# A change to a kernel

A Trainium2 kernel in Tile for eight cores. Each change is traced through the code before it is run; then its result is given, and at the end why.

## The inputs

From the reference program:

~~~python
kernel_name = 'mk_adaln_d1_jaxref_r8_544310'
~~~

The reference program's inputs, by name, type and shape, before any split over the cores:

~~~text
L0_attn_hidden_states: bfloat16 [8, 512, 128]
L0_attn_ln1_g: bfloat16 [128]
L0_attn_ln1_b: bfloat16 [128]
L0_attn_ln2_g: bfloat16 [128]
L0_attn_ln2_b: bfloat16 [128]
L0_attn_q_U: bfloat16 [128, 16, 48]
L0_attn_q_V: bfloat16 [16, 48, 8]
L0_attn_q_b: bfloat16 [16, 8]
L0_attn_k_U: bfloat16 [128, 16, 48]
L0_attn_k_V: bfloat16 [16, 48, 8]
L0_attn_k_b: bfloat16 [16, 8]
L0_attn_v_U: bfloat16 [128, 16, 48]
L0_attn_v_V: bfloat16 [16, 48, 8]
L0_attn_v_b: bfloat16 [16, 8]
L0_attn_out_U: bfloat16 [128, 96]
L0_attn_out_V: bfloat16 [96, 128]
L0_attn_out_b: bfloat16 [128]
L0_attn_fc1_U: bfloat16 [128, 64]
L0_attn_fc1_V: bfloat16 [64, 512]
L0_attn_fc1_b: bfloat16 [512]
L0_attn_fc2_U: bfloat16 [512, 64]
L0_attn_fc2_V: bfloat16 [64, 128]
L0_attn_fc2_b: bfloat16 [128]
L0_ffn_norm_weight: bfloat16 [128]
L0_ffn_router_w: bfloat16 [8, 128]
L0_ffn_sw1: bfloat16 [128, 512]
L0_ffn_sb1: bfloat16 [512]
L0_ffn_sw2: bfloat16 [512, 128]
L0_ffn_sb2: bfloat16 [128]
L0_ffn_ew1: bfloat16 [8, 128, 512]
L0_ffn_eb1: bfloat16 [8, 512]
L0_ffn_ew2: bfloat16 [8, 512, 128]
L0_ffn_eb2: bfloat16 [8, 128]
L0_c: bfloat16 [8, 128]
L0_wmod: bfloat16 [128, 768]
~~~

## The kernel

This version passes the check below.

~~~python
import contextlib
from concourse import mybir, bass
F = mybir.dt.float32
B = mybir.dt.bfloat16
R = mybir.dt.float32r
I32 = mybir.dt.int32
A = mybir.ActivationFunctionType
OP = mybir.AluOpType
AX = mybir.AxisListType
CORES = ("core_a", "core_b", "hbm")
NEG = -1.0e30
P = 128
NT = 4
def input_shard_spec():
    return {
        "L0_attn_hidden_states": (CORES, None, None),
        "L0_c": (CORES, None),
    }
def kernel(tc, ins, outs):
    nc = tc.nc
    g = lambda n: ins["L0_" + n]
    with (
        tc.sbuf_pool(name="per", bufs=1) as per,
        tc.sbuf_pool(name="wk", bufs=2) as wk,
        contextlib.ExitStack() as stack,
    ):
        ps0 = tc.psum_pool(name="ps0", bufs=2)
        ps = ps0.__enter__()
        dma = [nc.sync, nc.scalar, nc.gpsimd]
        def T(shape, dt, name):
            return per.tile(shape, dt, name=name)
        ccol = T([P, 1], B, "ccol")
        nc.scalar.dma_start(out=ccol[:], in_=g("c").rearrange("a p -> p a"))
        wmod = T([P, 768], B, "wmod")
        nc.scalar.dma_start(out=wmod[:], in_=g("wmod")[:, :])
        nc.scalar.preload_act_table_set("natural_log_exp_and_others")
        x_bf = T([P, NT, P], B, "x_bf")
        nc.sync.dma_start(out=x_bf[:], in_=g("attn_hidden_states")[0].rearrange("(n p) d -> p n d", p=P))
        U = {}
        V = {}
        for w in "kqv":
            U[w] = T([P, 768], B, "U" + w)
            V[w] = T([P, 6, 8], B, "V" + w)
        ldU = lambda w, e: e.dma_start(out=U[w][:], in_=g("attn_%s_U" % w).rearrange("d h r -> d (h r)"))
        ldV = lambda w, e: e.dma_start(out=V[w][:], in_=g("attn_%s_V" % w).rearrange("h r e -> (h r) e").rearrange("(p j) e -> p j e", j=6))
        ldU("k", nc.sync)
        ldV("k", nc.sync)
        ldU("q", nc.sync)
        ldV("q", nc.sync)
        prmA = T([4, P], B, "prmA")
        for r0, nm in ((0, "attn_k_b"), (1, "attn_q_b")):
            nc.sync.dma_start(out=prmA[r0:r0 + 1, :], in_=g(nm)[:, :].rearrange("h e -> (h e)").rearrange("(a p) -> a p", p=P))
        nc.sync.dma_start(out=prmA[2:3, :], in_=g("attn_ln1_g").rearrange("(a p) -> a p", p=P))
        nc.sync.dma_start(out=prmA[3:4, :], in_=g("attn_ln1_b").rearrange("(a p) -> a p", p=P))
        ldU("v", nc.sync)
        ldV("v", nc.sync)
        outU = T([P, 96], B, "outU")
        nc.sync.dma_start(out=outU[:], in_=g("attn_out_U")[:, :])
        outV = T([96, P], B, "outV")
        nc.sync.dma_start(out=outV[:], in_=g("attn_out_V")[:, :])
        prm = T([64, P], B, "prm")
        r = 0
        rows = {}
        for nm, n in (("attn_v_b", 1), ("attn_ln2_g", 1), ("attn_ln2_b", 1), ("attn_fc1_b", 4), ("ffn_norm_weight", 1),
                      ("ffn_sb1", 4), ("ffn_eb1", 32), ("ffn_router_w", 8)):
            ap = g(nm)
            src = ap[:, :] if len(ap.shape) == 2 else ap
            if len(ap.shape) == 1:
                src = ap.rearrange("(a p) -> a p", p=P)
            elif nm == "ffn_eb1":
                src = ap.rearrange("e (c p) -> (e c) p", p=P)
            elif nm == "attn_v_b":
                src = ap[:, :].rearrange("h e -> (h e)").rearrange("(a p) -> a p", p=P)
            nc.sync.dma_start(out=prm[r:r + n, :], in_=src)
            rows[nm] = r
            r += n
        nrows = r
        brow = T([1, 2, P], B, "brow")
        nc.sync.dma_start(out=brow[:, 0, :], in_=g("attn_out_b").rearrange("(a p) -> a p", a=1))
        nc.sync.dma_start(out=brow[:, 1, :], in_=g("attn_fc2_b").rearrange("(a p) -> a p", a=1))
        f1U = T([P, 64], B, "f1U")
        nc.sync.dma_start(out=f1U[:], in_=g("attn_fc1_U")[:, :])
        f1V = T([64, 512], B, "f1V")
        nc.sync.dma_start(out=f1V[:], in_=g("attn_fc1_V")[:, :])
        f2U = T([P, 4, 64], B, "f2U")
        nc.sync.dma_start(out=f2U[:], in_=g("attn_fc2_U").rearrange("(c p) r -> p c r", p=P))
        f2V = T([64, P], B, "f2V")
        nc.sync.dma_start(out=f2V[:], in_=g("attn_fc2_V")[:, :])
        eb2 = T([9, P], B, "eb2")
        nc.sync.dma_start(out=eb2[0:8, :], in_=g("ffn_eb2")[:, :])
        nc.sync.dma_start(out=eb2[8:9, :], in_=g("ffn_sb2").rearrange("(a p) -> a p", a=1))
        w1 = T([P, 9, 512], B, "w1")
        w2 = T([P, 9, 4, P], B, "w2")
        onesb = T([P, P], B, "onesb")
        nc.vector.memset(onesb[:], 1.0)
        zer = T([P, 512], B, "zer")
        nc.vector.memset(zer[:], 0.0)
        ident = T([P, P], B, "ident")
        nc.gpsimd.affine_select(out=ident[:], in_=onesb[:], compare_op=OP.is_equal, fill=0.0, base=0,
                                pattern=[[-1, P]], channel_multiplier=1)
        hm0 = T([P, 16], B, "hm0")
        hmask = T([P, 16], B, "hmask")
        nc.gpsimd.affine_select(out=hm0[:], in_=onesb[:, 0:16], compare_op=OP.is_ge, fill=0.0, base=0,
                                pattern=[[-8, 16]], channel_multiplier=1)
        nc.gpsimd.affine_select(out=hmask[:], in_=hm0[:], compare_op=OP.is_ge, fill=0.0, base=7,
                                pattern=[[8, 16]], channel_multiplier=-1)
        mA = T([P, P], B, "mA")
        nc.gpsimd.affine_select(out=mA[:], in_=zer[:, 0:P], compare_op=OP.is_ge, fill=NEG, base=0,
                                pattern=[[-1, P]], channel_multiplier=1)
        epsc = T([P, 1], F, "epsc")
        nc.vector.memset(epsc[:], 1e-5)
        kmask = T([P, 4], F, "kmask")
        nc.vector.tensor_reduce(kmask[:], hmask[:].rearrange("p (j hh) -> p hh j", j=4), axis=AX.X, op=OP.add)
        identR = T([P, P], R, "identR")
        nc.vector.tensor_copy(identR[:], ident[:])
        Va = T([P, NT, 16, 9], B, "Va")
        comb = T([P, NT, 9], F, "comb")
        nhalf = T([P, 4], F, "nhalf")
        st = {}
        def act_rsqrt(out, var, n, tag):
            lv = wk.tile([P, n], F, name="lv" + tag)
            nc.scalar.activation(lv[:], var, A.Ln, bias=epsc[:])
            st["exp"] = nc.scalar.activation(out, lv[:], A.Exp, scale=-0.5)
        def pool_rsqrt(out, var, eps, n, tag):
            v = wk.tile([P, n], F, name="prs" + tag)
            nc.gpsimd.tensor_scalar(v[:], var, eps, None, op0=OP.add)
            return nc.gpsimd.tensor_tensor(out, v[:], nhalf[:, 0:n], op=OP.pow)
        ca = wk.tile([P, 1], F, name="ca")
        nc.vector.scalar_tensor_tensor(ca[:], ccol[:], -1.0, ccol[:], op0=OP.mult, op1=OP.max)
        ce = wk.tile([P, 1], F, name="ce")
        nc.scalar.activation(ce[:], ca[:], A.Exp, scale=-1.0)
        cn = wk.tile([P, 1], F, name="cn")
        nc.vector.scalar_tensor_tensor(cn[:], ccol[:], 0.0, ce[:], op0=OP.is_ge, op1=OP.max)
        cd = wk.tile([P, 1], F, name="cd")
        nc.vector.tensor_scalar(cd[:], ce[:], 1.0, None, op0=OP.add)
        nc.vector.tensor_mul(cn[:], cn[:], ccol[:])
        nc.vector.reciprocal(cd[:], cd[:])
        nc.vector.tensor_mul(cn[:], cn[:], cd[:])
        csil = T([P, P], B, "csil")
        nc.vector.tensor_scalar(csil[:], onesb[:], cn[:], None, op0=OP.mult)
        mod = T([P, 6, P], F, "mod")
        warm_ps = ps.tile([P, 512], F, name="dmy", bufs=1)
        def warm(n):
            for _ in range(n):
                nc.tensor.matmul(warm_ps[:], lhsT=onesb[:], rhs=zer[:], start=True, stop=True)
        pe_pro = tc.manual_schedule(engines={mybir.EngineType.PE})
        pe_pro.__enter__()
        warm(5)
        ups = {}
        def fold_t(w):
            ups[w] = ps.tile([P, 768], B, name="ex")
            for j in range(6):
                nc.tensor.transpose(ups[w][:, j * P:(j + 1) * P], U[w][:].rearrange("d (p j) -> d j p", j=6)[:, j, :], ident[:])
        fold_t("k")
        mps = ps.tile([P, 512], F, name="acc")
        nc.tensor.matmul(mps[:, 0:256], lhsT=csil[:], rhs=wmod[:, 0:256], start=True, stop=True)
        fold_t("q")
        warm(3)
        scA = T([P, P], F, "scA")
        nc.vector.tensor_scalar(scA[:], mps[:, P:2 * P], 1.0, None, op0=OP.add)
        nc.scalar.copy(mod[:, 0, :], mps[:, 0:P])
        def stats(src_of, n, tag):
            st = wk.tile([P, n, 6], F, name="st" + tag)
            mv = wk.tile([P, n, 2], F, name="mv" + tag)
            for i in range(n):
                nc.vector.bn_stats(st[:, i, :], src_of(i))
            for i in range(n):
                nc.vector.bn_aggr(mv[:, i, :], st[:, i, :])
            return mv
        bc = lambda t, n=NT: t.unsqueeze(1).to_broadcast([P, n, P])
        mv = stats(lambda i: x_bf[:, i, :], NT, "x")
        rs = wk.tile([P, NT], F, name="rsx")
        act_rsqrt(rs[:], mv[:, :, 1], NT, "x")
        h = T([P, NT, P], F, "h")
        xn = T([P, NT, P], F, "xn")
        n1 = T([P, NT, P], R, "n1")
        for i in range(NT):
            nc.vector.scalar_tensor_tensor(xn[:, i, :], x_bf[:, i, :], mv[:, i, 0:1], scA[:], op0=OP.subtract, op1=OP.mult)
        for i in range(NT):
            nc.vector.scalar_tensor_tensor(h[:, i, :], xn[:, i, :], rs[:, i:i + 1], mod[:, 0, :], op0=OP.mult, op1=OP.add)
        mv = stats(lambda i: h[:, i, :], NT, "h")
        rs = wk.tile([P, NT], F, name="rsh")
        act_rsqrt(rs[:], mv[:, :, 1], NT, "h")
        nmr = wk.tile([P, NT], F, name="nmrh")
        nc.vector.scalar_tensor_tensor(nmr[:], mv[:, :, 0], -1.0, rs[:], op0=OP.mult, op1=OP.mult)
        for i in range(NT):
            if i % 2:
                nc.scalar.activation(n1[:, i, :], h[:, i, :], A.Identity, bias=nmr[:, i:i + 1], scale=rs[:, i:i + 1])
            else:
                nc.vector.tensor_scalar(n1[:, i, :], h[:, i, :], mv[:, i, 0:1], rs[:, i:i + 1], op0=OP.subtract, op1=OP.mult)
        ISQ = 1.0 / (8.0 ** 0.5)
        Wfv = T([P, P], R, "Wfv")
        vbd = {}
        Wf = {}
        for w in "kqv":
            vbd[w] = T([P, 6, 16, 8], B, "vbd" + w)
            nc.gpsimd.tensor_tensor(vbd[w][:], V[w][:].unsqueeze(2).to_broadcast([P, 6, 16, 8]),
                                    hmask[:].unsqueeze(1).unsqueeze(3).to_broadcast([P, 6, 16, 8]), op=OP.mult)
        nc.gpsimd.memset(Va[:, :, :, 8:9], 1.0)
        nc.gpsimd.memset(comb[:], 1.0)
        nc.gpsimd.memset(nhalf[:], -0.5)
        def fold(w):
            vb = vbd[w]
            ut = T([P, 768], B, "ut" + w)
            nc.scalar.copy(ut[:], ups[w][:])
            wps = ps.tile([P, 512], F, name="mx")
            for j in range(6):
                nc.tensor.matmul(wps[:, 0:P], lhsT=ut[:, j * P:(j + 1) * P], rhs=vb[:, j, :, :].rearrange("p h e -> p (h e)"),
                                 start=(j == 0), stop=(j == 5))
            Wf[w] = Wfv if w == "v" else T([P, P], R, "Wf" + w)
            nc.scalar.activation(Wf[w][:], wps[:, 0:P], A.Copy, scale=ISQ if w == "q" else 1.0)
        fold("k")
        fold("q")
        cpa = ps.tile([P, 512], B, name="pv", bufs=1)
        nc.tensor.transpose(cpa[:, 0:4], prmA[:], ident[0:4, 0:4])
        colA = T([P, 4], F, "colA")
        nc.vector.tensor_copy(colA[:], cpa[:, 0:4])
        qbs = T([P, 1], F, "qbs")
        nc.vector.tensor_scalar(qbs[:], colA[:, 1:2], ISQ, None, op0=OP.mult)
        kbm = T([P, 4], F, "kbm")
        nc.vector.tensor_scalar(kbm[:], kmask[:], colA[:, 0:1], None, op0=OP.mult)
        warm(6)
        fold_t("v")
        x1T = T([P, 512], R, "x1T")
        xps = [ps.tile([P, 512], F, name="acc") for _ in range(2)]
        for i in (2, 3, 0, 1):
            nc.tensor.matmul(xps[i // 2][:, (i % 2) * P:(i % 2 + 1) * P], lhsT=n1[:, i, :], rhs=identR[:], start=True, stop=True)
        nc.vector.tensor_scalar(x1T[:, 256:512], xps[1][:, 0:256], colA[:, 2:3], colA[:, 3:4], op0=OP.mult, op1=OP.add)
        nc.scalar.activation(x1T[:, 0:256], xps[0][:, 0:256], A.Identity, bias=colA[:, 3:4], scale=colA[:, 2:3])
        warm(2)
        fold("v")
        warm(1)
        pe_pro.__exit__(None, None, None)
        ps0.__exit__(None, None, None)
        psA = stack.enter_context(tc.psum_pool(name="psA", bufs=1, reuse_waits="tile"))
        psB_cm = tc.psum_pool(name="psB", bufs=1, reuse_waits="tile")
        psB = psB_cm.__enter__()
        def ext(dt=F, w=512):
            return psA.tile([P, w], dt, name="oth", bufs=1)
        def sct():
            return psB.tile([P, 2, 512], F, name="sc", bufs=3)
        QT = T([P, 512], R, "QT")
        KT = T([P, 4, 512], R, "KT")
        kps = sct()
        nc.tensor.matmul(kps[:, 0, :], lhsT=Wf["k"][:], rhs=x1T[:], start=True, stop=True)
        qps = sct()
        nc.tensor.matmul(qps[:, 0, :], lhsT=Wf["q"][:], rhs=x1T[:], start=True, stop=True)
        nc.scalar.activation(KT[:, 0, :], kps[:, 0, :], A.Identity, bias=kbm[:, 0:1], scale=kmask[:, 0:1])
        nc.vector.tensor_scalar(QT[:, 256:512], qps[:, 0, 256:512], qbs[:], None, op0=OP.add)
        KF = T([P, 512], F, "KF")
        nc.vector.tensor_scalar(KF[:], kps[:, 0, :], colA[:, 0:1], None, op0=OP.add)
        for hh in range(1, 4):
            nc.gpsimd.tensor_scalar(KT[:, hh, :], KF[:], kmask[:, hh:hh + 1], None, op0=OP.mult)
        nc.gpsimd.dma_start(out=w1[:, 8, :], in_=g("ffn_sw1")[:, :])
        nc.gpsimd.dma_start(out=w2[:, 8, :, :], in_=g("ffn_sw2").rearrange("(c p) o -> p c o", p=P))
        for e2 in range(4):
            nc.gpsimd.dma_start(out=w1[:, 2 * e2:2 * e2 + 2, :], in_=g("ffn_ew1")[2 * e2:2 * e2 + 2].rearrange("e d h -> d e h"))
            nc.gpsimd.dma_start(out=w2[:, 2 * e2:2 * e2 + 2, :, :], in_=g("ffn_ew2")[2 * e2:2 * e2 + 2].rearrange("e (c p) o -> p e c o", p=P))
        nc.vector.tensor_scalar(QT[:, 0:256], qps[:, 0, 0:256], qbs[:], None, op0=OP.add)
        def make_v():
            vps = ext()
            for i in range(NT):
                nc.tensor.matmul(vps[:, i * P:(i + 1) * P], lhsT=x1T[:, i * P:(i + 1) * P], rhs=Wfv[:], start=True, stop=True)
            nc.vector.tensor_copy(Va[:, :, :, 0:8], vps[:].rearrange("p (n h e) -> p n h e", n=NT, h=16))
        col = T([P, 64], F, "col")
        rw = T([P, 8], B, "rw")
        C = lambda nm, k=0: col[:, rows[nm] + k:rows[nm] + k + 1]
        def columns():
            cps = ext(B, 1024)
            nc.tensor.transpose(cps[:, 0:nrows], prm[0:nrows, :], ident[0:nrows, 0:nrows])
            nc.vector.tensor_copy(col[:, 0:nrows], cps[:, 0:nrows])
            nc.gpsimd.tensor_copy(rw[:], col[:, rows["ffn_router_w"]:rows["ffn_router_w"] + 8])
            vbb = st["vbb"] = T([P, P], B, "vbb")
            nc.gpsimd.tensor_scalar(vbb[:], onesb[:], C("attn_v_b"), 1.0, op0=OP.mult, op1=OP.mult)
        ouT = T([96, P], B, "ouT")
        fT = T([64, 5, P], B, "fT")
        Wo = T([P, P], B, "Wo")
        F1 = T([P, 512], B, "F1")
        F2 = T([P, 4, P], B, "F2")
        brows = T([P, 2, P], F, "brows")
        hb = T([P, NT, P], F, "hb")
        def ffold1():
            tps = ext(B, 1024)
            nc.tensor.transpose(tps[0:96, 0:P], outU[:], ident[:])
            nc.tensor.transpose(tps[0:64, P:2 * P], f1U[:], ident[:])
            for cki in range(4):
                nc.tensor.transpose(tps[0:64, (2 + cki) * P:(3 + cki) * P], f2U[:, cki, :], ident[:])
            nc.vector.tensor_copy(ouT[:], tps[0:96, 0:P])
            nc.vector.tensor_copy(fT[:], tps[0:64, P:6 * P].rearrange("p (a b) -> p a b", b=P))
        def ffold2():
            wps = ext()
            nc.tensor.matmul(wps[:, 0:P], lhsT=ouT[:], rhs=outV[:], start=True, stop=True)
            nc.vector.tensor_copy(Wo[:], wps[:, 0:P])
        def ffold3():
            wps = ext()
            nc.tensor.matmul(wps[:], lhsT=fT[:, 0, :], rhs=f1V[:], start=True, stop=True)
            nc.vector.tensor_copy(F1[:], wps[:])
        def ffold4():
            wps = ext()
            for cki in range(4):
                nc.tensor.matmul(wps[:, cki * P:(cki + 1) * P], lhsT=fT[:, 1 + cki, :], rhs=f2V[:], start=True, stop=True)
            nc.vector.tensor_mul(F2[:], wps[:].rearrange("p (a b) -> p a b", b=P), bc(gate["a"][:]))
        scB = T([P, P], F, "scB")
        xg = T([P, NT, P], F, "xg")
        def scale_w2():
            for e in (8, 0, 1, 2, 3, 4, 5, 6, 7):
                nc.gpsimd.tensor_mul(w2[:, e, :, :], w2[:, e, :, :], bc(gate["b"][:]))
                if e == 8:
                    nc.gpsimd.tensor_mul(eb2[:], eb2[:], gate["b"][0:9, :])
        gate = {}
        def mod_rest():
            mp2 = ext()
            nc.tensor.matmul(mp2[:], lhsT=csil[:], rhs=wmod[:, 256:768], start=True, stop=True)
            nc.vector.tensor_copy(mod[:, 2:6, :], mp2[:].rearrange("p (a b) -> p a b", b=P))
            for nm, i in (("a", 2), ("b", 5)):
                s = T([P, P], F, "gs" + nm)
                nc.gpsimd.tensor_scalar(s[:], mod[:, i, :], 0.0, 2.0, op0=OP.is_ge, op1=OP.mult)
                nc.gpsimd.tensor_scalar(s[:], s[:], -1.0, 1.0, op0=OP.add, op1=OP.mult)
                gt = T([P, P], F, "gate" + nm)
                nc.gpsimd.tensor_mul(gt[:], s[:], mod[:, i, :])
                nc.gpsimd.tensor_scalar(gt[:], gt[:], 0.25, 1.0, op0=OP.max, op1=OP.mult)
                nc.gpsimd.tensor_mul(gt[:], gt[:], s[:])
                gate[nm] = gt
            nc.gpsimd.tensor_scalar(scB[:], mod[:, 4, :], 1.0, 1.0, op0=OP.add, op1=OP.mult)
        def ffold5():
            bps = ext()
            nc.tensor.matmul(bps[:, 0:P], lhsT=st["vbb"][:], rhs=Wo[:], start=True, stop=False, skip_group_check=True)
            nc.tensor.matmul(bps[:, 0:P], lhsT=onesb[0:1, :], rhs=brow[:, 0, :], start=False, stop=True, skip_group_check=True)
            nc.tensor.matmul(bps[:, P:2 * P], lhsT=onesb[0:1, :], rhs=brow[:, 1, :], start=True, stop=True, skip_group_check=True)
            nc.vector.tensor_copy(brows[:], bps[:, 0:2 * P].rearrange("p (a b) -> p a b", b=P))
            nc.gpsimd.tensor_add(hb[:], h[:], bc(brows[:, 0, :]))
            t = T([P, P], F, "gfb")
            nc.gpsimd.tensor_mul(t[:], gate["a"][:], brows[:, 1, :])
            nc.gpsimd.tensor_add(xg[:], x_bf[:], bc(t[:]))
        rj = lambda j: slice(32 * j, 32 * j + 32)
        units = [(3, jp, (hh,)) for hh in range(4) for jp in range(2)]
        units += [(2, jp, (hh,)) for hh in range(4) for jp in range(2)]
        units += [(1, jp, (2 * x, 2 * x + 1)) for x in range(2) for jp in range(2)]
        units += [(0, jp, (0, 1, 2, 3)) for jp in range(2)]
        pTs = {}
        pvt = {}
        def pvtile():
            st["pv"] = psA.tile([P, 512], F, name="pv", bufs=1)
            return st["pv"][:, 0:288].rearrange("p (a h e) -> p a h e", a=2, e=9)
        def warm2(n):
            if 0 in pvt:
                for _ in range(n):
                    nc.tensor.matmul(st["pv"][:, 288:512], lhsT=onesb[:], rhs=zer[:, 0:224], start=True, stop=True, skip_group_check=True)
        def front(u):
            s, jp, hhs = units[u]
            W = (s + 1) * P
            n = len(hhs)
            sc = sct()
            for k, hh in enumerate(hhs):
                for b in range(2):
                    j = 2 * jp + b
                    nc.tensor.matmul(sc[:, b, k * W:(k + 1) * W], lhsT=QT[rj(j), s * P:(s + 1) * P], rhs=KT[rj(j), hh, 0:W],
                                     start=(k == 0), stop=False, skip_group_check=True)
            for k in range(n):
                for b in range(2):
                    nc.tensor.matmul(sc[:, b, (k + 1) * W - P:(k + 1) * W], lhsT=ident[:], rhs=mA[:], start=False, stop=True, skip_group_check=True)
            small = n > 2
            nm = wk.tile([P, 2, n], B if small else F, name="nm%d" % n, bufs=4)
            nc.vector.tensor_reduce(nm[:], sc[:, :, 0:n * W].rearrange("p b (k w) -> p b k w", w=W), axis=AX.X, op=OP.max, negate=True)
            def finish():
                ex = wk.tile([P, 2, n, W], B, name="ex%d" % (n * W), bufs=4)
                if small:
                    for b in range(2):
                        nc.tensor.matmul(sc[:, b, :].rearrange("p (k w) -> p k w", w=W), lhsT=ident[:],
                                         rhs=nm[:, b, :].unsqueeze(2).to_broadcast([P, n, W]), start=False, stop=True, skip_group_check=True)
                    st["exp"] = nc.scalar.activation(ex[:].rearrange("p b n w -> p b (n w)"), sc[:], A.Exp)
                else:
                    for b in range(2):
                        for k in range(n):
                            st["exp"] = nc.scalar.activation(ex[:, b, k, :], sc[:, b, k * W:(k + 1) * W], A.Exp, bias=nm[:, b, k:k + 1])
                pT = wk.tile([P, 2, n, s + 1, P], B, name="pT%d" % (n * W), bufs=6)
                nc.sync.dma_start_transpose(out=pT[:].rearrange("p b n k q -> p (b n k) q"), in_=ex[:].rearrange("p b n w -> p (b n w)"))
                pTs[u] = pT
            return finish
        def back(u):
            s, jp, hhs = units[u]
            G = 0 if s >= 2 else 1
            if G not in pvt:
                pvt[G] = pvtile()
            pT = pTs.pop(u)
            for b in range(2):
                for k, hh in enumerate(hhs):
                    hd = 4 * (2 * jp + b) + hh
                    for kt in range(s + 1):
                        nc.tensor.matmul(pvt[G][:, s % 2, hd, :], lhsT=pT[:, b, k, kt, :], rhs=Va[:, kt, hd, :],
                                         start=(kt == 0), stop=(kt == s), skip_group_check=True)
        def normalise(G):
            ctx = T([P, 2, 16, 8], B, "ctx%d" % G)
            rd = wk.tile([P, 2, 16], F, name="rd")
            nc.vector.reciprocal(rd[:], pvt[G][:, :, :, 8])
            nc.vector.tensor_mul(ctx[:], pvt[G][:, :, :, 0:8], rd[:].unsqueeze(3).to_broadcast([P, 2, 16, 8]))
            return ctx
        G1, G2 = (2, 2), (0, 2)
        fillers = [None, make_v, None, mod_rest, None, columns, None, ffold1, None, ffold2, None, ffold3, None, ffold4, None, ffold5, scale_w2]
        LAG = 6
        with tc.manual_schedule(engines={mybir.EngineType.PE}):
            pend = {}
            for u in range(len(units) + 2):
                late = pend.pop(u - 2, None)
                if late:
                    late()
                if u < len(units):
                    pend[u] = front(u)
                if u - 1 in pend and len(units[u - 1][2]) < 4:
                    pend.pop(u - 1)()
                if u >= LAG and u - LAG < 16:
                    back(u - LAG)
                f = fillers.pop(0) if fillers else None
                if f:
                    f()
        xm = T([P, NT, P], F, "xm")
        x2T = T([P, 512], B, "x2T")
        nT = T([P, 512], B, "nT")
        cbT = T([9, 512], B, "cbT")
        nosync = mybir.DependencyInfo(mybir.DependencyClass.NoSync, mybir.DependencyReason.DATA)
        def mid(G, ctx, oth):
            t0, n = G
            N = n * P
            sl = slice(t0 * P, t0 * P + N)
            tg = slice(t0, t0 + n)
            v2 = lambda t: t.rearrange("p (a b) -> p a b", b=P)
            cp = oth(B, 1024)
            for o in range(n):
                nc.tensor.transpose(cp[:, o * P:(o + 1) * P], ctx[:, o, :, :].rearrange("p h e -> p (h e)"), ident[:])
            cT = wk.tile([P, N], B, name="cT")
            nc.vector.tensor_copy(cT[:], cp[:, 0:N])
            ap = oth()
            for o in range(n):
                nc.tensor.matmul(ap[:, o * P:(o + 1) * P], lhsT=cT[:, o * P:(o + 1) * P], rhs=Wo[:], start=True, stop=True)
            h2 = wk.tile([P, n, P], F, name="h2")
            nc.vector.tensor_add(h2[:], v2(ap[:, 0:N]), hb[:, tg, :])
            mv2 = stats(lambda o: h2[:, o, :], n, "m")
            rs2 = wk.tile([P, n], F, name="rs2")
            if t0 == 2:
                act_rsqrt(rs2[:], mv2[:, :, 1], n, "m")
                po = None
            else:
                po = pool_rsqrt(rs2[:], mv2[:, :, 1], 1e-5, n, "a")
            n2 = wk.tile([P, n, P], B, name="n2")
            for o in range(n):
                nc.vector.tensor_scalar(n2[:, o, :], h2[:, o, :], mv2[:, o, 0:1], rs2[:, o:o + 1], op0=OP.subtract, op1=OP.mult)
            xh = wk.tile([P, n, P], F, name="xh")
            xi = nc.gpsimd.tensor_mul(xh[:], h2[:], bc(gate["a"][:], n))
            if po:
                tc.add_manual_dep(xi.ins, po.ins.name, nosync, reason="the root first")
            nc.gpsimd.tensor_add(xh[:], xh[:], xg[:, tg, :])
            yield
            tp = oth(B, 1024)
            for o in range(n):
                nc.tensor.transpose(tp[:, o * P:(o + 1) * P], n2[:, o, :], ident[:])
            nc.vector.tensor_scalar(x2T[:, sl], tp[:, 0:N], C("attn_ln2_g"), C("attn_ln2_b"), op0=OP.mult, op1=OP.add)
            yield
            gl = wk.tile([P, 4, N], B, name="gl")
            for c2 in range(2):
                hp = psC.tile([P, 512], F, name="ha", bufs=2)
                for c in (2 * c2, 2 * c2 + 1):
                    o = (c % 2) * N
                    nc.tensor.matmul(hp[:, o:o + N], lhsT=F1[:, c * P:(c + 1) * P], rhs=x2T[:, sl], start=True, stop=True)
                for c in (2 * c2, 2 * c2 + 1):
                    o = (c % 2) * N
                    gi = nc.scalar.activation(gl[:, c, :], hp[:, o:o + N], A.Gelu_apprx_tanh, bias=C("attn_fc1_b", c))
                    tc.add_manual_dep(gi.ins, st["exp"].ins.name, nosync, reason="one table load")
            yield
            mp = oth()
            for o in range(n):
                for c in range(4):
                    nc.tensor.matmul(mp[:, o * P:(o + 1) * P], lhsT=gl[:, c, o * P:(o + 1) * P], rhs=F2[:, c, :], start=(c == 0), stop=(c == 3))
            nc.vector.tensor_add(xm[:, tg, :], v2(mp[:, 0:N]), xh[:])
            mv3 = stats(lambda o: xm[:, t0 + o, :], n, "m")
            rs3 = wk.tile([P, n], F, name="rs3")
            pool_rsqrt(rs3[:], mv3[:, :, 1], 1e-5, n, "b")
            h3 = wk.tile([P, n, P], F, name="h3")
            for o in range(n):
                nc.vector.scalar_tensor_tensor(h3[:, o, :], xm[:, t0 + o, :], mv3[:, o, 0:1], scB[:], op0=OP.subtract, op1=OP.mult)
            for o in range(n):
                nc.vector.scalar_tensor_tensor(h3[:, o, :], h3[:, o, :], rs3[:, o:o + 1], mod[:, 3, :], op0=OP.mult, op1=OP.add)
            sq = wk.tile([P, P], F, name="sq")
            ms = wk.tile([P, n], F, name="ms")
            for o in range(n):
                nc.vector.tensor_tensor_reduce(sq[:], h3[:, o, :], h3[:, o, :], 1.0 / 128.0, 1e-8, OP.mult, OP.add, ms[:, o:o + 1])
            rr = wk.tile([P, n], F, name="rr")
            nc.gpsimd.tensor_tensor(rr[:], ms[:], nhalf[:, 0:n], op=OP.pow)
            nn = wk.tile([P, n, P], B, name="nn")
            for o in range(n):
                nc.vector.tensor_scalar(nn[:, o, :], h3[:, o, :], rr[:, o:o + 1], None, op0=OP.mult)
            yield
            tp = oth(B, 1024)
            for o in range(n):
                nc.tensor.transpose(tp[:, o * P:(o + 1) * P], nn[:, o, :], ident[:])
            nc.vector.tensor_scalar(nT[:, sl], tp[:, 0:N], C("ffn_norm_weight"), None, op0=OP.mult)
            yield
            lp = oth()
            for o in range(n):
                nc.tensor.matmul(lp[:, o * 8:o * 8 + 8], lhsT=nT[:, (t0 + o) * P:(t0 + o + 1) * P], rhs=rw[:], start=True, stop=True)
            pr = wk.tile([P, n, 8], F, name="pr")
            nc.scalar.activation(pr[:], lp[:, 0:n * 8].rearrange("p (a b) -> p a b", b=8), A.Tanh, scale=0.5)
            nc.vector.tensor_scalar(pr[:], pr[:], 0.5, 0.5, op0=OP.mult, op1=OP.add)
            m8 = wk.tile([P, n, 8], F, name="m8")
            pm = wk.tile([P, n, 8], F, name="pm")
            for o in range(n):
                nc.vector.max(m8[:, o, :], pr[:, o, :])
                nc.vector.scalar_tensor_tensor(pm[:, o, :], pr[:, o, :], m8[:, o, 1:2], pr[:, o, :], op0=OP.is_ge, op1=OP.mult)
            dn = wk.tile([P, n], F, name="dn")
            nc.vector.tensor_reduce(dn[:], pm[:], axis=AX.X, op=OP.add)
            nc.vector.tensor_scalar(dn[:], dn[:], 1e-6, None, op0=OP.add)
            nc.vector.reciprocal(dn[:], dn[:])
            nc.vector.tensor_mul(comb[:, tg, 0:8], pm[:], dn[:].unsqueeze(2).to_broadcast([P, n, 8]))
            cbb = wk.tile([P, n, 9], B, name="cbb")
            nc.gpsimd.tensor_copy(cbb[:], comb[:, tg, :])
            yield
            tp = oth(B, 1024)
            for o in range(n):
                nc.tensor.transpose(tp[0:9, o * P:(o + 1) * P], cbb[:, o, :], ident[:])
            nc.vector.tensor_copy(cbT[:, sl], tp[0:9, 0:N])
            yield
        acc = T([P, NT, P], F, "moeacc")
        mine = T([P, NT, P], B, "mine")
        seen = set()
        def hidden(e, t0, n):
            N = n * P
            hs = wk.tile([P, 4, 512], B, name="hs", bufs=3)
            bias = lambda c: C("ffn_sb1", c) if e == 8 else C("ffn_eb1", e * 4 + c)
            per_bank = 512 // N
            for c0 in range(0, 4, per_bank):
                if n == 4:
                    act = c0 != 1
                else:
                    act = c0 == 0 or e % 2 == 0
                hp = psC.tile([P, 512], F, name="ha" if act else "hd", bufs=2)
                for c in range(c0, c0 + per_bank):
                    o = (c - c0) * N
                    nc.tensor.matmul(hp[:, o:o + N], lhsT=w1[:, e, c * P:(c + 1) * P], rhs=nT[:, t0 * P:t0 * P + N], start=True, stop=True)
                for c in range(c0, c0 + per_bank):
                    o = (c - c0) * N
                    if act:
                        nc.scalar.activation(hs[:, c, 0:N], hp[:, o:o + N], A.Relu, bias=bias(c))
                    else:
                        nc.vector.tensor_scalar(hs[:, c, 0:N], hp[:, o:o + N], bias(c), 0.0, op0=OP.add, op1=OP.max)
            return hs
        def output(e, t0, n, hs, last=False):
            op_ = psC.tile([P, 512], F, name="acc", bufs=2)
            for o in range(n):
                for c in range(4):
                    nc.tensor.matmul(op_[:, o * P:(o + 1) * P], lhsT=hs[:, c, o * P:(o + 1) * P], rhs=w2[:, e, c, :],
                                     start=(c == 0 and (e != 8 or o == 0)), stop=(c == 3 and e != 8), skip_group_check=(e == 8))
            def combine():
                if e == 8:
                    for o in range(n):
                        nc.tensor.matmul(op_[:, o * P:(o + 1) * P], lhsT=cbT[:, (t0 + o) * P:(t0 + o + 1) * P], rhs=eb2[:], start=False, stop=True, skip_group_check=True)
                prev = acc if t0 in seen else xm
                if e == 8:
                    nc.vector.tensor_add(acc[:, t0:t0 + n, :], op_[:, 0:n * P].rearrange("p (a b) -> p a b", b=P), prev[:, t0:t0 + n, :])
                else:
                    for o in range(n):
                        t = t0 + o
                        fin = last or (last is None and t >= 2)
                        nc.vector.scalar_tensor_tensor((mine if fin else acc)[:, t, :], op_[:, o * P:(o + 1) * P], comb[:, t, e:e + 1],
                                                       (acc if t in seen else xm)[:, t, :], op0=OP.mult, op1=OP.add)
                for o in range(n):
                    seen.add(t0 + o)
            return combine
        with tc.manual_schedule(engines={mybir.EngineType.PE}):
            ctx1 = normalise(0)
            m1 = mid(G1, ctx1, ext)
            next(m1)
            next(m1)
            for u in range(16, len(units)):
                back(u)
            ctx2 = normalise(1)
            psB_cm.__exit__(None, None, None)
            psC = stack.enter_context(tc.psum_pool(name="psC", bufs=2, reuse_waits="tile"))
            next(m1)
            m2 = mid(G2, ctx2, lambda dt=F, w=512: psA.tile([P, w], dt, name="pv", bufs=1))
            next(m2)
            next(m1)
            next(m2)
            next(m2)
            next(m1)
            hs8 = hidden(8, 2, 2)
            next(m1)
            next(m2)
            hs0 = hidden(0, 2, 2)
            cb8 = output(8, 2, 2, hs8)
            hs1 = hidden(1, 2, 2)
            next(m1)
            cb8()
            output(0, 2, 2, hs0)()
            hs2 = hidden(2, 2, 2)
            output(1, 2, 2, hs1)()
            next(m2)
            output(2, 2, 2, hs2)()
            next(m2)
            pend = hidden(3, 0, 4)
            for e in range(3, 8):
                nxt = hidden(e + 1, 0, 4) if e < 7 else hidden(8, 0, 2)
                if e == 4:
                    next(m2)
                output(e, 0, 4, pend, last=None if e == 7 else False)()
                pend = nxt
            for e, e2 in ((8, 0), (0, 1), (1, 2), (2, None)):
                nxt = hidden(e2, 0, 2) if e2 is not None else None
                output(e, 0, 2, pend, last=(e == 2))()
                pend = nxt
        for G in (G1, G2):
            every = T([P, 8, 2 * P], B, "every%d" % G[0])
            with tc.collective(replica_groups=[list(range(8))], shared_outs=[every[:]], sems=1) as cc:
                (recv,) = cc.sems
                cc.remote_dma_broadcast_einops(every[:], mine[:, G[0]:G[0] + 2, :].rearrange("p n d -> p (n d)"), remote_sem=recv, repeat="R p f -> S p R f")
                cc.wait_inc(recv, 16, acquire=[every[:]])
            for o in range(2):
                s0 = (G[0] + o) * P
                (nc.sync, nc.scalar)[o].dma_start(out=outs[0][:, s0:s0 + P, :].rearrange("r p d -> p r d"), in_=every[:, :, o * P:(o + 1) * P])
~~~

## The check

Each version is built for the chip and then run in the instruction-level simulator with its race detector on. The run must end, and the outputs must be finite and agree with the reference within bounds. A version can fail by a data race, a semaphore race, a deadlock, NaN or inf, wrong values, a read of memory that it has not written, or a refusal by the build. The simulator fills memory that was never written with NaN and refuses most reads of bytes that still belong to an earlier tile. Tile gives a tile its slot at its first write; tiles of one tag take their slots in the order in which the code first writes them, while other ready work may be reordered; a deadlock over slots is found when the kernel is built.

## Change 1, to the kernel above

~~~diff
--- before.py
+++ after.py
@@ -397,22 +397,6 @@
             return ctx
         G1, G2 = (2, 2), (0, 2)
         fillers = [None, make_v, None, mod_rest, None, columns, None, ffold1, None, ffold2, None, ffold3, None, ffold4, None, ffold5, scale_w2]
-        LAG = 6
-        with tc.manual_schedule(engines={mybir.EngineType.PE}):
-            pend = {}
-            for u in range(len(units) + 2):
-                late = pend.pop(u - 2, None)
-                if late:
-                    late()
-                if u < len(units):
-                    pend[u] = front(u)
-                if u - 1 in pend and len(units[u - 1][2]) < 4:
-                    pend.pop(u - 1)()
-                if u >= LAG and u - LAG < 16:
-                    back(u - LAG)
-                f = fillers.pop(0) if fillers else None
-                if f:
-                    f()
         xm = T([P, NT, P], F, "xm")
         x2T = T([P, 512], B, "x2T")
         nT = T([P, 512], B, "nT")
@@ -429,6 +413,7 @@
                 nc.tensor.transpose(cp[:, o * P:(o + 1) * P], ctx[:, o, :, :].rearrange("p h e -> p (h e)"), ident[:])
             cT = wk.tile([P, N], B, name="cT")
             nc.vector.tensor_copy(cT[:], cp[:, 0:N])
+            yield
             ap = oth()
             for o in range(n):
                 nc.tensor.matmul(ap[:, o * P:(o + 1) * P], lhsT=cT[:, o * P:(o + 1) * P], rhs=Wo[:], start=True, stop=True)
@@ -526,12 +511,12 @@
             hs = wk.tile([P, 4, 512], B, name="hs", bufs=3)
             bias = lambda c: C("ffn_sb1", c) if e == 8 else C("ffn_eb1", e * 4 + c)
             per_bank = 512 // N
-            for c0 in range(0, 4, per_bank):
+            def step(c0):
                 if n == 4:
                     act = c0 != 1
                 else:
                     act = c0 == 0 or e % 2 == 0
-                hp = psC.tile([P, 512], F, name="ha" if act else "hd", bufs=2)
+                hp = psC.tile([P, 512], F, name="ha" if act else "hd", bufs=2 if act else 1)
                 for c in range(c0, c0 + per_bank):
                     o = (c - c0) * N
                     nc.tensor.matmul(hp[:, o:o + N], lhsT=w1[:, e, c * P:(c + 1) * P], rhs=nT[:, t0 * P:t0 * P + N], start=True, stop=True)
@@ -541,71 +526,92 @@
                         nc.scalar.activation(hs[:, c, 0:N], hp[:, o:o + N], A.Relu, bias=bias(c))
                     else:
                         nc.vector.tensor_scalar(hs[:, c, 0:N], hp[:, o:o + N], bias(c), 0.0, op0=OP.add, op1=OP.max)
-            return hs
-        def output(e, t0, n, hs, last=False):
-            op_ = psC.tile([P, 512], F, name="acc", bufs=2)
-            for o in range(n):
+            return hs, [lambda c0=c0: step(c0) for c0 in range(0, 4, per_bank)]
+        def output(e, t0, n, hs, last=()):
+            box = []
+            def step(o):
+                if not box:
+                    box.append(psC.tile([P, 512], F, name="acc", bufs=3))
+                op_ = box[0][:, o * P:(o + 1) * P]
+                t = t0 + o
                 for c in range(4):
-                    nc.tensor.matmul(op_[:, o * P:(o + 1) * P], lhsT=hs[:, c, o * P:(o + 1) * P], rhs=w2[:, e, c, :],
-                                     start=(c == 0 and (e != 8 or o == 0)), stop=(c == 3 and e != 8), skip_group_check=(e == 8))
-            def combine():
+                    nc.tensor.matmul(op_, lhsT=hs[:, c, o * P:(o + 1) * P], rhs=w2[:, e, c, :], start=(c == 0), stop=(c == 3 and e != 8))
                 if e == 8:
-                    for o in range(n):
-                        nc.tensor.matmul(op_[:, o * P:(o + 1) * P], lhsT=cbT[:, (t0 + o) * P:(t0 + o + 1) * P], rhs=eb2[:], start=False, stop=True, skip_group_check=True)
-                prev = acc if t0 in seen else xm
+                    nc.tensor.matmul(op_, lhsT=cbT[:, t * P:(t + 1) * P], rhs=eb2[:], start=False, stop=True)
+                prev = (acc if t in seen else xm)[:, t, :]
+                dst = (mine if t in last else acc)[:, t, :]
+                seen.add(t)
                 if e == 8:
-                    nc.vector.tensor_add(acc[:, t0:t0 + n, :], op_[:, 0:n * P].rearrange("p (a b) -> p a b", b=P), prev[:, t0:t0 + n, :])
+                    nc.vector.tensor_add(dst, op_, prev)
                 else:
-                    for o in range(n):
-                        t = t0 + o
-                        fin = last or (last is None and t >= 2)
-                        nc.vector.scalar_tensor_tensor((mine if fin else acc)[:, t, :], op_[:, o * P:(o + 1) * P], comb[:, t, e:e + 1],
-                                                       (acc if t in seen else xm)[:, t, :], op0=OP.mult, op1=OP.add)
-                for o in range(n):
-                    seen.add(t0 + o)
-            return combine
+                    nc.vector.scalar_tensor_tensor(dst, op_, comb[:, t, e:e + 1], prev, op0=OP.mult, op1=OP.add)
+            return [lambda o=o: step(o) for o in range(n)]
+        def weave(a, b):
+            steps = [((i + 0.5) / len(a), 0, f) for i, f in enumerate(a)] + [((i + 0.5) / len(b), 1, f) for i, f in enumerate(b)]
+            for _, _, f in sorted(steps, key=lambda x: x[:2]):
+                f()
+        def warm3(n):
+            if n:
+                w = psC.tile([P, 512], F, name="hd", bufs=1)
+                for _ in range(n):
+                    nc.tensor.matmul(w[:], lhsT=onesb[:], rhs=zer[:], start=True, stop=True)
         with tc.manual_schedule(engines={mybir.EngineType.PE}):
-            ctx1 = normalise(0)
-            m1 = mid(G1, ctx1, ext)
-            next(m1)
+            pend = {}
+            backs = list(range(16))
+            hook = {}
+            for u in range(len(units) + 2):
+                late = pend.pop(u - 2, None)
+                if late:
+                    late()
+                if u < len(units):
+                    pend[u] = front(u)
+                if u - 1 in pend and len(units[u - 1][2]) < 4:
+                    pend.pop(u - 1)()
+                want = u - 5 if u < 17 else {17: 13, 18: 15}.get(u, 16)
+                while backs and backs[0] < want:
+                    back(backs.pop(0))
+                if u == 18:
+                    ctx1 = normalise(0)
+                    m1 = mid(G1, ctx1, ext)
+                if u in (19, 20, 21):
+                    next(m1)
+                f = fillers.pop(0) if fillers else None
+                if f:
+                    f()
+            psB_cm.__exit__(None, None, None)
+            psC = stack.enter_context(tc.psum_pool(name="psC", bufs=2, reuse_waits="tile"))
             next(m1)
             for u in range(16, len(units)):
                 back(u)
             ctx2 = normalise(1)
-            psB_cm.__exit__(None, None, None)
-            psC = stack.enter_context(tc.psum_pool(name="psC", bufs=2, reuse_waits="tile"))
-            next(m1)
             m2 = mid(G2, ctx2, lambda dt=F, w=512: psA.tile([P, w], dt, name="pv", bufs=1))
             next(m2)
             next(m1)
             next(m2)
+            warm3(4)
             next(m2)
+            next(m2)
+            warm3(5)
             next(m1)
-            hs8 = hidden(8, 2, 2)
+            h0, s0 = hidden(0, 2, 2)
+            weave(s0, [])
             next(m1)
             next(m2)
-            hs0 = hidden(0, 2, 2)
-            cb8 = output(8, 2, 2, hs8)
-            hs1 = hidden(1, 2, 2)
-            next(m1)
-            cb8()
-            output(0, 2, 2, hs0)()
-            hs2 = hidden(2, 2, 2)
-            output(1, 2, 2, hs1)()
-            next(m2)
-            output(2, 2, 2, hs2)()
-            next(m2)
-            pend = hidden(3, 0, 4)
-            for e in range(3, 8):
-                nxt = hidden(e + 1, 0, 4) if e < 7 else hidden(8, 0, 2)
-                if e == 4:
+            jobs = [(1, 2, 2), (2, 2, 2), (8, 2, 2)] + [(e, 0, 4) for e in range(3, 8)] + [(8, 0, 2), (0, 0, 2), (1, 0, 2), (2, 0, 2)]
+            cur = (0, 2, 2), h0
+            for i, j in enumerate(jobs + [None]):
+                if j == (8, 2, 2):
+                    next(m1)
+                if j == (3, 0, 4):
                     next(m2)
-                output(e, 0, 4, pend, last=None if e == 7 else False)()
-                pend = nxt
-            for e, e2 in ((8, 0), (0, 1), (1, 2), (2, None)):
-                nxt = hidden(e2, 0, 2) if e2 is not None else None
-                output(e, 0, 2, pend, last=(e == 2))()
-                pend = nxt
+                    next(m2)
+                if j == (6, 0, 4):
+                    next(m2)
+                hn, sn = hidden(*j) if j else (None, [])
+                (e, t0, n), hc = cur
+                last = (2, 3) if e == 7 else (0, 1) if j is None else ()
+                weave(sn, output(e, t0, n, hc, last))
+                cur = j, hn
         for G in (G1, G2):
             every = T([P, 8, 2 * P], B, "every%d" % G[0])
             with tc.collective(replica_groups=[list(range(8))], shared_outs=[every[:]], sems=1) as cc:
~~~

### Trace

1. The diff, hunk by hunk.
- Hunk 1 removes the unit loop with `LAG = 6`. It is rebuilt later, inside the last `manual_schedule` block.
- Hunk 2 adds a `yield` in `mid` after `cT`, so `mid` has eight stops instead of seven.
- Hunk 3 turns the bank loop of `hidden` into `step(c0)` closures. The `hd` tag goes from `bufs=2` to 1, and `hidden` returns `hs` and a list.
- Hunk 4 rewrites `output` per token tile with tag `acc` at `bufs=3`, and adds `weave` and `warm3`. The merged loop carries `backs`, `want`, `normalise(0)` at `u == 18` and three `next(m1)`. It closes `psB` after the loop, opens `psC`, and walks a `jobs` list.

2. PSUM space. `psA` has `oth` 1 and `pv` 1, two banks. `psB` has 3 slots of `[P, 2, 512]` fp32, six banks, so eight in all. `psC` now has `ha` 2 + `hd` 1 + `acc` 3 = 6 banks, in place of 2+2+2. `warm3` uses `hd` with the same `bufs=1`. The space closes.

3. Stops of `m1`. They are y1 cT, y2 xh, y3 x2T, y4 gl, y5 nn, y6 nT, y7 cbb, y8 cbT. `len(units)` is 8+8+4+2 = 22, so `u` runs 0..23. `u in (19, 20, 21)` gives y1..y3, which use only `ext`. `psC` is bound before the next `next(m1)`, which is y4 and the first use of `psC`. After that come y5, y6 (before `hidden(0, 2, 2)`, which reads `nT`), y7 (before `output(0,...)`, which reads `comb`), and y8 at `j == (8, 2, 2)`, before the output of expert 8 reads `cbT`. This closes.

4. Stops of `m2`. y1, y2, y3 and y4 come before `warm3(5)`, and y5 before the jobs. y6 and y7 come at `j == (3, 0, 4)`, before `hidden` reads `nT[:, 0:512]` and before `comb` is read. y8 comes at `(6, 0, 4)`, before expert 8 is output for tiles 0 and 1. This closes.

5. Fillers. There are 17 entries, popped one per trip, so `ffold5` is at u=15 and `scale_w2` at u=16. `hb`, `xg`, `gate` and `Wo` are therefore written before `m1` starts at u=19. This closes.

6. `backs` by hand. The line is `want = u - 5 if u < 17 else {17: 13, 18: 15}.get(u, 16)`, and the loop is `while backs and backs[0] < want: back(backs.pop(0))`.
- u=5: want 0, none.
- u=6: want 1, `back(0)`.
- u=14: want 9, `back(8)`.
- u=16: want 11, `back(10)`; 0..10 are done.
- u=17: want 13, `back(11)` and `back(12)`.
- u=18: want 15, `back(13)` and `back(14)`. The comparison is strict, so 15 stays.
- u=19: want 16, `back(15)`.
Every unit popped has its `pTs` entry: `finish` of unit u-1 runs at trip u, so unit 15 is ready from u=16.

7. Is `pvt[0]` complete when `normalise(0)` runs? At u=18, after that while loop, the code executes `ctx1 = normalise(0)`. `normalise` is a plain function, not a generator, so its instructions are traced at that point: `nc.vector.reciprocal(rd[:], pvt[G][:, :, :, 8])` and `nc.vector.tensor_mul(ctx[:], pvt[G][:, :, :, 0:8], ...)`. Both cover all 2×16 heads.
Unit 15 is still in `backs`. Units 8..15 are `(2, jp, (hh,))` for hh 0..3, jp 0..1, so unit 15 is `(2, 1, (3,))`. It writes `pvt[0][:, s % 2, hd, :]` with s%2 = 0 and `hd = 4 * (2 * jp + b) + hh` = 11 and 15.

8. Could another unit have written those columns? Heads 11 and 15 at a=0 need s=2, jp=1, hh=3, and only unit 15 has that. Units 0..7 have s=3 and write a=1. `warm2` is not called, and it would write columns 288:512 in any case. With 9 fp32 per head, head 11 is columns 99..107 and head 15 is columns 135..143 of the `pv` tile. No instruction writes them under this tile before the reads.

9. Could scheduling move `back(15)` ahead of the read? It is traced later, at u=19. Dependencies follow the traced order, so the write waits on the earlier read and not the reverse. PE is also under `manual_schedule`. The suspicion stands on every schedule: `reciprocal` reads columns 107 and 143, and `tensor_mul` reads the rest, before their matmuls.

10. What do those bytes hold? The slot comes from `psA`, opened after `ps0` closed. `ps0` took `ex` 2, `acc` 2, `mx` 2, `pv` 1 and `dmy` 1, all eight banks. Whichever bank `pv` takes was therefore used by an earlier tile. The low columns, bytes 396..575, hold old data in most of these banks, including `ex` and `dmy`. In a bank where only a few bytes were written they may never have been written. The simulator refuses most reads of bytes of an earlier tile and fills unwritten memory with NaN. Either way it is a read ahead of its writer. The Trainium skill's PSUM page adds that nothing in the chip guards such a read: a start matmul clears status bits, not data.

11. Remaining slots. `pT512` with six slots serves units 0..7 and 16..21. The last six wait only on backs of units 0..7, the last of which, `back(7)`, is at u=13. `pT384` serves units 8..15: unit 14 is written at u=15, after `back(8)` at u=14, and unit 15 at u=16, after `back(9)` at u=15. No cycle appears.

12. `hidden` and `output`. `hs` with `bufs=3` has two live at once, `cur` and `hn`. In `output`, one tile finishes its accumulation, with `start=(c == 0)` per 128 columns, before the next starts in the same bank. The second start clears bits over the bank, but the first group is already done. Expert 8 ends with the `eb2` matmul, `start=False, stop=True`, directly after its own four. This closes.

13. `last`. Tiles 2 and 3 get experts 0, 1, 2, 8, 3..7 and are written to `mine` at e == 7. Tiles 0 and 1 get 3..7, 8, 0, 1, 2 and are written at `j is None`. `mine` is complete before the collectives.

14. Weighing. The rebuilt pool layout, the stops and the expert order hold. The `want` table leaves unit 15 until trip 19 while `normalise(0)` runs at trip 18, so heads 11 and 15 of token tile 2 are read before any write. This is certain on every schedule and precedes everything downstream. The forecast is a refused read of unwritten or stale PSUM bytes.

Verdict before the run: it reads memory that it has not written, or goes out of bounds (chance of passing: 3 in 100).

### Result

The version read memory that it had not written, or went out of bounds.

~~~text
concourse.bass_interp.WorkerFailure: Worker process crashed during simulation: 1 (exit code 1), 2 (exit code 1), 3 (exit code 1), 4 (exit code 1), 5 (exit code 1), 6 (exit code 1), 7 (exit code 1), 8 (exit code 1)
Worker 1 raised RuntimeError: Attempt to read data for psum tensor pv_503 (id: 24) accessed memory that's potentially conflicting with
- ex_314 (line 151, id: 8)
(The other workers' errors are in this exception's `raised`, and on stderr.)
~~~

## Trying a fix

Step 7 found this fault: `pv_503` is `pvt[0]`, and heads 11 and 15 still hold bytes of `ex_314`, an earlier tile of `ps0`, when `normalise(0)` reads them. The count wanted at trip 18 must be 16, so that `back(15)` precedes that read.

~~~diff
--- before.py
+++ after.py
@@ -568,5 +568,5 @@
                 if u - 1 in pend and len(units[u - 1][2]) < 4:
                     pend.pop(u - 1)()
-                want = u - 5 if u < 17 else {17: 13, 18: 15}.get(u, 16)
+                want = u - 5 if u < 17 else {17: 13}.get(u, 16)
                 while backs and backs[0] < want:
                     back(backs.pop(0))
~~~

Trip 18 now wants 16, so units 13, 14 and 15 are issued before `normalise(0)`, and all 288 columns of the tile are written. The `pTs` entry of unit 15 exists since trip 16, and no pool changes size. The remaining risk is a second fault that this early stop hid, in the new six-bank `psC` layout or the job order; steps 2 to 5 and 11 to 13 hold on a recount. Chance of passing: 88 in 100.

The patched version passed the check.

The run confirms that the bytes of `ex_314` were reached because unit 15 was still unissued, and it shows no second fault. It says nothing of a chip, on which the patched version was not run. The patch cures the fault: all sixteen units are traced before the read. It gives up only the later place of `back(15)`, which now shares trip 18 with units 13 and 14. The printed code shows no other place to mend.

## Why change 1 failed

The stated check decides the case: most reads of bytes that still belong to an earlier tile are refused, and this read was. Before the change `normalise(0)` stood after the whole unit loop, whose last back, `back(15)`, ran at u=21, so all sixteen units were issued before the read.

A chip would be harmed as well: two heads of token tile 2 would be normalised from stale data, which no start matmul clears, as the Trainium skill's PSUM page says.

The trace in hindsight. Steps 6, 7 and 8 decided it, and step 9 rightly keeps the read ahead of the later write. Step 10 left open whether the bytes were stale or unwritten; the message settles that they were stale. The trace named no second fault, and the run of the patched version showed none. That run also bears out, for the version as a whole, the pool layout, the stops and the expert order that steps 2 to 5 and 11 to 13 accepted.

To carry over. When a drain schedule is rewritten as a table of bounds beside a fixed trip for the consumer, count by hand with the loop's strict comparison which producers have been issued at that trip, and compare with every column the consumer reads.
